# Filler memsets on the Pool queue among the row gathers of the ordered path, with a scratch tile for them

A Trainium2 kernel in Tile, reviewed for correctness before it was run.

## The reference

~~~python
import numpy as np
import jax
import jax.numpy as jnp
def _softmax(x, axis=-1):
    return jax.nn.softmax(x, axis=axis)
def _gelu(x):
    return jax.nn.gelu(x, approximate=True)
def _silu(x):
    return jax.nn.silu(x)
def _sigmoid(x):
    return jax.nn.sigmoid(x)
def _layernorm(x, axis=-1, eps=1e-05):
    m = jnp.mean(x, axis=axis, keepdims=True)
    v = jnp.var(x, axis=axis, keepdims=True)
    return (x - m) / jnp.sqrt(v + eps)
def _scatter_add(tgt, idx, src, axis=0):
    return tgt.at[idx].add(src)
def _segment_sum(src, seg, n):
    return jax.ops.segment_sum(src, seg, n)
kernel_name = 'mk_gnn_resnorm_d1_gnn_r8_859a8e'
def setup_inputs(seed: int=0):
    np.random.seed(seed)
    _w = jnp.asarray
    def _rec_inputs():
        import jax
        import jax.numpy as jnp
        _gk = jax.random.key(seed)
        x = -0.0003713 + 1 * jax.random.normal(jax.random.fold_in(_gk, 1), (12500, 128), jnp.float32)
        src = jax.random.randint(jax.random.fold_in(_gk, 2), (200000,), 0, 12500, jnp.int32)
        dst = jax.random.randint(jax.random.fold_in(_gk, 3), (200000,), 0, 12500, jnp.int32)
        _o = jnp.argsort(dst, stable=True)
        src = src[_o]
        dst = dst[_o]
        edge_type_8 = jax.random.randint(jax.random.fold_in(_gk, 12), (200000,), 0, 8, jnp.int32)
        return (x, src, dst, edge_type_8)
    x, src, dst, edge_type_8 = _rec_inputs()
    def _L0_gnn_setup():
        import jax, jax.numpy as jnp
        import numpy as np
        N_NODES = 12500
        N_EDGES = 200000
        HIDDEN = 128
        N_REL = 8
        N_BASES = 8
        N_LAYERS = 2
        def _rgcn_conv(x, src, dst, et, basis, comp, root, bias):
            W = jnp.einsum('rb,bio->rio', comp, basis)
            xw = jnp.einsum('ni,rio->nro', x, W)
            msgs = xw[src, et]
            seg = dst * N_REL + et
            summed = jax.ops.segment_sum(msgs, seg, num_segments=N_NODES * N_REL)
            cnt = jax.ops.segment_sum(jnp.ones((msgs.shape[0],), x.dtype), seg, num_segments=N_NODES * N_REL)
            mean = summed / jnp.maximum(cnt, 1.0)[:, None]
            agg = mean.reshape(N_NODES, N_REL, HIDDEN).sum(axis=1)
            return agg + x @ root + bias
        key = jax.random.key(seed)
        ks = jax.random.split(key, 8)
        x = jax.random.normal(ks[0], (N_NODES, HIDDEN), dtype=jnp.float32)
        edge_index = jax.random.randint(ks[1], (2, N_EDGES), 0, N_NODES, dtype=jnp.int64)
        edge_type = jax.random.randint(ks[2], (N_EDGES,), 0, N_REL, dtype=jnp.int64)
        s = 1.0 / np.sqrt(HIDDEN)
        basis = jax.random.normal(ks[3], (N_LAYERS, N_BASES, HIDDEN, HIDDEN), dtype=jnp.float32) * s
        comp = jax.random.normal(ks[4], (N_LAYERS, N_REL, N_BASES), dtype=jnp.float32) * (1.0 / np.sqrt(N_BASES))
        root = jax.random.normal(ks[5], (N_LAYERS, HIDDEN, HIDDEN), dtype=jnp.float32) * s
        bias = jnp.zeros((N_LAYERS, HIDDEN), dtype=jnp.float32)
        return {'x': x, 'edge_index': edge_index, 'edge_type': edge_type, 'basis': basis, 'comp': comp, 'root': root, 'bias': bias}
    _L0_gnn_all = _L0_gnn_setup()
    _L0_gnn_in = {k: v for k, v in _L0_gnn_all.items() if k in ('basis', 'comp', 'root', 'bias')}
    del _L0_gnn_all
    return {'x': x, 'src': src, 'dst': dst, 'edge_type_8': edge_type_8, 'L0_gnn_basis': _L0_gnn_in['basis'], 'L0_gnn_comp': _L0_gnn_in['comp'], 'L0_gnn_root': _L0_gnn_in['root'], 'L0_gnn_bias': _L0_gnn_in['bias']}
def reference(x, src, dst, edge_type_8, L0_gnn_basis, L0_gnn_comp, L0_gnn_root, L0_gnn_bias):
    import jax
    import jax.numpy as jnp
    def _L0_gnn_ref(x, edge_index, edge_type, basis, comp, root, bias):
        import jax, jax.numpy as jnp
        import numpy as np
        N_NODES = 12500
        N_EDGES = 200000
        HIDDEN = 128
        N_REL = 8
        N_BASES = 8
        N_LAYERS = 2
        def _rgcn_conv(x, src, dst, et, basis, comp, root, bias):
            W = jnp.einsum('rb,bio->rio', comp, basis)
            xw = jnp.einsum('ni,rio->nro', x, W)
            msgs = xw[src, et]
            seg = dst * N_REL + et
            summed = jax.ops.segment_sum(msgs, seg, num_segments=N_NODES * N_REL)
            cnt = jax.ops.segment_sum(jnp.ones((msgs.shape[0],), x.dtype), seg, num_segments=N_NODES * N_REL)
            mean = summed / jnp.maximum(cnt, 1.0)[:, None]
            agg = mean.reshape(N_NODES, N_REL, HIDDEN).sum(axis=1)
            return agg + x @ root + bias
        src, dst = (edge_index[0], edge_index[1])
        h = x
        for l in range(N_LAYERS):
            h_new = _rgcn_conv(h, src, dst, edge_type, basis[l], comp[l], root[l], bias[l])
            h_new = jax.nn.relu(h_new)
            h = h_new + h
        return h
    edge_index = jnp.stack([src, dst])
    x = _layernorm(x + _L0_gnn_ref(x, edge_index, edge_type_8, L0_gnn_basis, L0_gnn_comp, L0_gnn_root, L0_gnn_bias), axis=-1)
    return x
_drawn_inputs = setup_inputs
def setup_inputs(seed=0):
    import zlib
    import numpy as np
    out = dict(_drawn_inputs(seed))
    spreads = {'L0_gnn_bias': (0.0, 0.1)}
    factors = {}
    for name, (base, spread) in spreads.items():
        noise = np.random.default_rng([zlib.crc32(name.encode()), seed]).standard_normal(out[name].shape)
        drawn = base * np.exp(spread * noise) if base else spread * noise
        out[name] = jnp.asarray(drawn.astype(out[name].dtype))
    for name, factor in factors.items():
        out[name] = (out[name] * factor).astype(out[name].dtype)
    return out
~~~

## The kernel before

This version passed the check below.

Parts that the change does not touch are left out, as marked.

~~~python
from contextlib import ExitStack
import concourse.bass as bass
import concourse.tile as tile
from concourse import mybir
from concourse.masks import make_identity
from concourse._compat import with_exitstack
F32 = mybir.dt.float32
F16 = mybir.dt.float16
I32 = mybir.dt.int32
BF16 = mybir.dt.bfloat16
AF = mybir.ActivationFunctionType
ALU = mybir.AluOpType
AX = mybir.AxisListType
PSUM = bass.MemoryType.PSUM
DRAM = bass.MemoryType.DRAM
P_MAX = 128
@with_exitstack
def general_path(
    ctx: ExitStack,
    tc: tile.TileContext,
    x: bass.AP,
    src: bass.AP,
# ... lines 23 to 29 left out
):
    nc = tc.nc
    P = 128
    N, D = x.shape
    E = src.shape[0]
    L, NB = basis.shape[0], basis.shape[1]
    R = comp.shape[1]
    NT = (N + P - 1) // P
    G = 4
    NACC = 2
    T = -(-E // (P * G)) * G
    NG = T // G
    FULL = E // T
    TAIL = E - FULL * T
    ROWS = NT * P * R
    SPARE = N * R + R
    assert SPARE + P <= ROWS and D == P and FULL == P - 1 and R * NT <= 1024
    const = ctx.enter_context(tc.tile_pool(name="g_const", bufs=1))
    dram = ctx.enter_context(tc.tile_pool(name="g_dram", bufs=1, space=DRAM))
    src_i = const.tile([P, T], I32, name="src_i")
    key_f = const.tile([P, T], F32, name="key_f")
    lo_h = const.tile([P, T], F16, name="lo_h")
    hk_f = const.tile([P, T], F32, name="hk_f")
    pad0 = 96
    with tc.tile_pool(name="g_edges", bufs=1) as ep:
        dst_i = ep.tile([P, T], I32, name="dst_i")
        et_i = ep.tile([P, T], I32, name="et_i")
        for dst_t, a, fill in ((src_i, src, 0), (dst_i, dst, N), (et_i, et, 0)):
            nc.vector.memset(dst_t[pad0:P, TAIL:], fill)
            for p0, p1 in ((0, 112), (112, FULL)):
                nc.sync.dma_start(dst_t[p0:p1, :], a[p0 * T:p1 * T].rearrange("(p t) -> p t", t=T))
            nc.sync.dma_start(dst_t[FULL:P, :TAIL], a[FULL * T:E].rearrange("(p t) -> p t", p=1))
        ia = ep.tile([P, T], I32, name="ia")
        fa = ep.tile([P, T], F32, name="fa")
        etf = ep.tile([P, T], F32, name="etf")
# ... lines 65 to 69 left out
        ib = ep.tile([P, T], I32, name="ib")
        fb = ep.tile([P, T], F32, name="fb")
# ... lines 72 to 74 left out
    ident = const.tile([P, P], F32, name="ident")
    make_identity(nc, ident)
    jmp = const.tile([P, P], I32, name="jmp")
    nc.gpsimd.iota(jmp, pattern=[[1, P]], base=0, channel_multiplier=-1)
    earlier = const.tile([P, P], F32, name="earlier")
    nc.vector.tensor_scalar(earlier, jmp, 0.0, None, op0=ALU.is_lt)
    lo_io = const.tile([P, P], F16, name="lo_io")
    nc.gpsimd.iota(lo_io, pattern=[[1, P]], base=0, channel_multiplier=0,
                   allow_small_or_imprecise_dtypes=True)
    hk_io = const.tile([P, NT * R], F16, name="hk_io")
    nc.gpsimd.iota(hk_io, pattern=[[1, NT * R]], base=0, channel_multiplier=0,
                   allow_small_or_imprecise_dtypes=True)
    spare = const.tile([P, 1], F32, name="spare")
    nc.gpsimd.iota(spare, pattern=[[0, 1]], base=SPARE, channel_multiplier=1,
                   allow_small_or_imprecise_dtypes=True)
    eps = const.tile([P, 1], F32, name="eps")
    nc.vector.memset(eps, 1e-5)
    FREE = ROWS * D // P
    ZC = FREE // 14
    accs = [[dram.tile([ROWS, D], F32, name=f"acc{l}_{i}") for i in range(NACC)] for l in range(L)]
    h1_d = dram.tile([N, D], F32, name="h1_d")
# ... lines 96 to 100 left out
    w_sb = const.tile([P, L, R + 1, D], F32, name="w_sb")
    bias_sb = const.tile([P, L, D], F32, name="bias_sb")
    x_sb = const.tile([P, NT, D], F32, name="x_sb")
    h1_sb = const.tile([P, NT, D], F32, name="h1_sb")
    inv = const.tile([P, NT * R], F32, name="inv")
    idx = const.tile([P, T], I32, name="idx")
    def weights():
        with tc.tile_pool(name="g_wload", bufs=1) as wp:
            comp_sb = wp.tile([P, L * R * NB], F32, name="comp_sb")
# ... lines 110 to 113 left out
            for l in range(L):
                b_sb = wp.tile([P, NB, D], F32, name="b_sb")
# ... lines 116 to 125 left out
        NF = N // P
# ... lines 127 to 131 left out
    def edges(l, table, cnt):
        AHEAD = 3
        with ExitStack() as es:
            gp = es.enter_context(tc.tile_pool(name=f"g_gp{l}", bufs=AHEAD + 2))
            wk = es.enter_context(tc.tile_pool(name=f"g_wk{l}", bufs=2))
            pk_p = es.enter_context(tc.tile_pool(name=f"g_pk{l}", bufs=3, space=PSUM))
            pa_p = es.enter_context(tc.tile_pool(name=f"g_pa{l}", bufs=3, space=PSUM))
            rows = {}
            def gather(g):
                rows[g] = gp.tile([P, G, D], F32, name="rows")
                for j in range(G):
                    t = g * G + j
                    nc.gpsimd.indirect_dma_start(
                        out=rows[g][:, j, :], out_offset=None, in_=table,
                        in_offset=bass.IndirectOffsetOnAxis(ap=src_i[:, t:t + 1], axis=0))
            for g in range(min(AHEAD, NG)):
                gather(g)
            for g in range(NG):
                ts = slice(g * G, (g + 1) * G)
                pk = pk_p.tile([P, G, P], F32, name="pk")
# ... lines 152 to 154 left out
                same = wk.tile([P, G, P], F32, name="same", bufs=3)
                nc.vector.tensor_tensor(same, pk, key_f[:, ts].unsqueeze(2).to_broadcast([P, G, P]),
                                        op=ALU.is_equal)
                if l == 0:
                    dup = wk.tile([P, G, P], F32, name="dup")
                    nc.vector.tensor_tensor(dup, same, earlier[:, None, :].to_broadcast([P, G, P]),
                                            op=ALU.mult)
                    n_dup = wk.tile([P, G], F32, name="n_dup")
                    nc.vector.tensor_reduce(n_dup, dup, axis=AX.X, op=ALU.max)
                    off = wk.tile([P, G], F32, name="off")
# ... lines 165 to 167 left out
                    lo1 = wk.tile([P, G, P], F16, name="lo1")
# ... lines 169 to 171 left out
                    hk1 = wk.tile([P, G, NT * R], F16, name="hk1")
# ... lines 173 to 182 left out
                pa = pa_p.tile([P, G, D], F32, name="pa")
                for j in range(G):
                    nc.tensor.matmul(pa[:, j, :], same[:, j, :], xg[:, j, :], start=True, stop=True)
                sums = gp.tile([P, G, D], F32, name="sums")
# ... lines 187 to 189 left out
                for j in range(G):
                    t = g * G + j
                    nc.gpsimd.indirect_dma_start(
                        out=accs[l][t % NACC],
                        out_offset=bass.IndirectOffsetOnAxis(ap=idx[:, t:t + 1], axis=0),
                        in_=sums[:, j, :], in_offset=None, compute_op=ALU.add)
    def nodes(l, h_sb):
        last = l == L - 1
        with ExitStack() as es:
            sp = es.enter_context(tc.tile_pool(name=f"g_sp{l}", bufs=2))
            wk = es.enter_context(tc.tile_pool(name=f"g_nw{l}", bufs=2))
            pt_p = es.enter_context(tc.tile_pool(name=f"g_pt{l}", bufs=2, space=PSUM))
            po_p = es.enter_context(tc.tile_pool(name=f"g_po{l}", bufs=2, space=PSUM))
            for nt in range(NT):
# ... lines 204 to 206 left out
                for i in range(NACC):
                    si = sp.tile([P, R * D], F32, name=f"s{i}")
# ... lines 209 to 211 left out
                diag = wk.tile([P, R, P], F32, name="diag")
# ... lines 213 to 215 left out
                mT = wk.tile([P, R + 1, P], F32, name="mT")
                for r0 in range(0, R + 1, 4):
                    r1 = min(r0 + 4, R + 1)
                    pt = pt_p.tile([P, 4, P], F32, name=f"pt{r0}", bufs=2)
# ... lines 220 to 227 left out
                po = po_p.tile([P, D], F32, name="po")
                for r in range(R + 1):
                    nc.tensor.matmul(po[:n], mT[:, r, :n], w_sb[:, l, r, :], start=(r == 0), stop=(r == R))
                y = wk.tile([P, D], F32, name="y")
                nc.vector.tensor_add(y[:n], po[:n], bias_sb[:n, l, :])
                h_new = wk.tile([P, D], F32, name="h_new") if last else h1_sb[:, nt, :]
# ... lines 234 to 238 left out
                v = wk.tile([P, D], F32, name="v")
                nc.vector.tensor_add(v[:n], h_new[:n], x_sb[:n, nt, :])
                st = wk.tile([P, nc.vector.BN_STATS_DIM], F32, name="st")
                nc.vector.bn_stats(st[:n], v[:n])
                mv = wk.tile([P, nc.vector.BN_AGGR_DIM], F32, name="mv")
                nc.vector.bn_aggr(mv[:n], st[:n])
                rs = wk.tile([P, 1], F32, name="rs")
                nc.scalar.activation(rs[:n], mv[:n, 1:2], AF.Sqrt, bias=eps[:n])
                nc.vector.reciprocal(rs[:n], rs[:n])
                o = wk.tile([P, D], F32, name="o")
                nc.vector.tensor_scalar(o[:n], v[:n], mv[:n, 0:1], rs[:n], op0=ALU.subtract, op1=ALU.mult)
                nc.scalar.dma_start(out[n0:n0 + n, :], o[:n])
    with tc.tile_pool(name="g_cntp", bufs=1, space=PSUM) as cp:
        cnt = cp.tile([P, 2, 512], F32, name="cnt")
        with tc.tile_pool(name="g_zp", bufs=1) as zp:
            zeros = zp.tile([P, ZC], F32, name="zeros")
# ... lines 255 to 266 left out
class Plan:
    def __init__(self, tc, lanes):
        nc = tc.nc
        self.engines = {"PE": nc.tensor, "ACT": nc.scalar, "DVE": nc.vector, "POOL": nc.gpsimd, "SP": nc.sync}
        self.sems = {e: tc.alloc_semaphore(f"s_{e}") for e in self.engines}
        self.lanes = {}
        for kind, n in lanes.items():
            for i in range(n):
                self.sems[kind, i] = tc.alloc_semaphore(f"s_{kind}{i}")
# ... lines 276 to 339 left out
        self.seen[proc, at] = dict(known)
        if lane is not None:
            self.last[proc] = me
        self.ops.append((proc, at, eng, emit, waits))
    seen = None
    last = None
    banks = ("ps", "py", "po", "pt", "ct")
    def emit(self):
        value = {e: {a: i + 1 for i, a in enumerate(sorted(s))} for e, s in self.signals.items()}
        end = max(i for i, op in enumerate(self.ops) if op[2] == "SP")
        for i, (proc, at, eng, emit, waits) in enumerate(self.ops):
            if i == end:
                self.landed(False)
            for p, a in sorted(waits.items(), key=str):
                self.engines[eng].wait_ge(self.sems[p], value[p][a] if p in value else a)
            ins = emit()
            if proc != eng:
                for x in ins if isinstance(ins, list) else [ins]:
                    x.then_inc(self.sems[proc], 16)
            elif at in value[eng]:
                ins.then_inc(self.sems[eng], 1)
    def landed(self, stores):
        for p in self.last:
            if (p[0] in ("hw", "aq")) == stores:
                self.engines["SP"].wait_ge(self.sems[p], self.count[p])
class Ring:
    def __init__(self, pool, n, shape, dtype, name):
        self.name, self.at = name, 0
        self.tiles = n if pool is None else [pool.tile(shape, dtype, name=f"{name}{i}") for i in range(n)]
    def take(self):
        i = self.at
        self.at = (i + 1) % len(self.tiles)
        return self.tiles[i], (self.name, i)
@with_exitstack
def ordered_path(
    ctx: ExitStack,
    tc: tile.TileContext,
    bad: bass.AP,
    x: bass.AP,
    src: bass.AP,
    dst: bass.AP,
    et: bass.AP,
    basis: bass.AP,
    comp: bass.AP,
    root: bass.AP,
    bias: bass.AP,
    out: bass.AP,
):
    nc = tc.nc
    P = 128
    N, D = x.shape
    E = src.shape[0]
    L, NB = basis.shape[0], basis.shape[1]
    R = comp.shape[1]
    NT = (N + P - 1) // P
    K = P // R
    T = -(-E // P)
    LAST = E - (T - 1) * P
    B = -(-T // P)
    BF = T // P
    TL = T - BF * P
    Q = 8
    NQ = -(-T // Q)
    G = 8
    NG = -(-T // G)
    GB = P // G
    HALO = 48
    C = P + 2 * HALO
    W = P + HALO
    S4 = 4
    AHEAD = 5
    CLOSE = 2
    LATE = 6
    H = R // 2
    S = 8
    GN = P * S
    NX = -(-N // GN)
    HA = 24
    FIRST = 10
    TABLE = 50
    SOLO = 50
    FLAG = 100
    SOON = 16
    LAG = 3
    DONE = NT - 4
    FULL = NQ - 4
    assert D == P and R * K == P and B == BF + 1 and 1 < TL and LAST < P and BF % 4 == 0 and Q == G and N % 2 == 0
    assert FULL == NQ - 4
    main = slice(HALO, HALO + P)
    const = ctx.enter_context(tc.tile_pool(name="const", bufs=1))
    dram = ctx.enter_context(tc.tile_pool(name="dram", bufs=1, space=DRAM))
    psum = ctx.enter_context(tc.tile_pool(name="psum", bufs=1, space=PSUM))
    def keep(shape, dtype, name):
        return const.tile(shape, dtype, name=name)
    y_d = dram.tile([N * R, D], F32, name="y_d")
    w_d = dram.tile([L, R * D, D], F32, name="w_d")
    idx = keep([P, B * P], I32, "idx")
    idy = keep([P, B * P], I32, "idy")
    kr = keep([P, B * P], F32, "kr")
    w = keep([P, B * P], F32, "w")
    near = keep([P, B * P], F32, "near")
    pos = keep([P, B, 2 * R], F32, "pos")
    w_sb = keep([P, L, R + 1, D], F32, "w_sb")
    bias_t = keep([P, L], F32, "bias_t")
    eps = keep([P, 1], F32, "eps")
    ones = keep([P, 1], F32, "ones")
    ident = keep([P, P], F32, "ident")
    id_h = keep([P, P], F16, "id_h")
    jmp = keep([P, P], I32, "jmp")
    iota_f = keep([P, 2 * P], F32, "iota_f")
    part = keep([P, 1], I32, "part")
    over = {}
    at = HA * P
    def early(n, dtype, name, cells):
        nonlocal at
        over[name] = (at, at + n, cells)
        at += n
        return lambda arena: arena[:, over[name][0]:over[name][1]].bitcast(dtype)
    eq_f = [early(S4 * 4 * C // 2, F16, f"eq{i}", [("eq", i, s) for s in range(S4)]) for i in range(2)]
    low_f = early(4 * C, I32, "low", ["low"])
    key_f = early(4 * C // 2, F16, "key", ["key"])
    b_f = early(L * NB * D, F32, "b_sb", [("b_sb", l) for l in range(L)])
    src_f = early(B * P, I32, "src_i", [("src", b) for b in range(B)] + [("src", BF, 1), ("pad", "src")])
    tu_f = [early(4 * P, F32, f"tu{i}", [("tu", i)] + [("tu", i, b) for b in range(4)]) for i in range(3)]
    dx_f = early(B * C, I32, "dx", [("dx", b) for b in range(B)] + [("dx", 0, n) for n in (1, 2, 3)]
                 + [("dx", BF, 1), ("pad", "dx")])
    ex_f = early(B * C, I32, "ex", [("ex", b) for b in range(B)] + [("ex", 0, n) for n in (1, 2, 3)]
                 + [("ex", BF, 1), ("pad", "ex")])
    arena = keep([P, max(at, NT * P)], F32, "arena")
    hT = arena[:, :NT * P]
    dx, ex = (f(arena).rearrange("p (b c) -> p b c", b=B) for f in (dx_f, ex_f))
    src_i = src_f(arena).rearrange("p (b c) -> p b c", b=B)
    b_sb = b_f(arena).rearrange("p (l c) -> p l c", l=L)
    key = key_f(arena).rearrange("p (b c) -> p b c", b=4)
    low = low_f(arena).rearrange("p (b c) -> p b c", b=4)
    turns = Ring(None, [f(arena).rearrange("p (b c) -> p b c", b=4) for f in tu_f], None, None, "tu")
    eqs = Ring(None, [f(arena).rearrange("p (s b c) -> p s b c", s=S4, b=4) for f in eq_f], None, None, "eq")
    def h_cells(j):
        return [("h", j)] + [c for a, b, cells in over.values() if a < (j + 1) * P and b > j * P for c in cells]
    comp_sb = keep([P, L * R * NB], F32, "comp_sb")
    first = keep([P, B], F32, "first")
    mine = keep([P, GB], F32, "mine")
    base = keep([P, B, GB // 2, 2], F32, "base")
    small = {n: keep([P, 1], t, n) for n, t in (
        ("nb_i", I32), ("nb_n", F32), ("p_in", I32), ("p_inf", F32), ("p_g", I32), ("p_gf", F32),
        ("p_r", I32), ("p_rf", F32), ("p_b", I32), ("p_bf", F32))}
    pick = keep([P, NB + K], F32, "pick")
    mix = keep([P, L * R], F32, "mix")
    mixer = keep([P, L * R, K], F32, "mixer")
    sel = keep([P, G, K], F32, "sel")
    spread = keep([P, B, GB], F32, "spread")
    rows_r = Ring(const, AHEAD + 2, [P, Q, D], F32, "rows")
    dm_t = keep([P, 2, Q * 2 * P], F32, "dm")
    sT_r = Ring(const, 2, [P, R, G, K], F32, "sT")
    pl_r = Ring(const, 3, [P, 2 * P], F32, "pl")
    ys_r = Ring(const, 4, [P, D], F32, "ys")
    carry_r = Ring(const, 2, [P, P], F32, "carry")
    id_k = keep([P, P], F32, "id_k")
    id_r = keep([P, P], F32, "id_r")
    nfirst = keep([P, B], F32, "nfirst")
    yr_r = Ring(const, 2, [P, R, D], F32, "y_row")
    xg_r = Ring(const, 2, [P, S, D], F32, "x_g")
    wide_r = Ring(const, 2, [P, GN], F32, "wide")
    st_r = Ring(const, 2, [P, S, nc.vector.BN_STATS_DIM + nc.vector.BN_AGGR_DIM + 1], F32, "st")
    bank = psum.tile([P, 4 * P], I32, name="cols")
    cols = bank[:, :P].bitcast(F16)
    key_p = bank[:, P:P + 2 * W].bitcast(F16).rearrange("p (b c) -> p b c", b=4)
    s_b = [(psum.tile([P, 4, P], F32, name=f"s{i}"), ("ps", i)) for i in range(2)]
    y_full = (psum.tile([P, 4, P], F32, name="y"), ("py", 0))
    y_b = [(y_full[0][:, 0, :], y_full[1])]
    po_b = [(psum.tile([P, 4, P], F32, name=f"po{i}"), ("po", i)) for i in range(2)]
    pt_b = (psum.tile([P, 4, P], F32, name="pt"), ("pt", 0))
    ct_b = (psum.tile([P, 4, P], F32, name="ct"), ("ct", 0))
    y_b.append((ct_b[0][:, 0, :], ct_b[1]))
    fails = keep([P, B + 4], F32, "fails")
    fix = keep([P, 3], F32, "fix")
    fix_i = keep([P, 1], I32, "fix_i")
    real = keep([P, B], F32, "real")
    part_f = keep([P, 1], F32, "part_f")
    span = keep([P, B], F32, "span")
    lsp = keep([P, 2], F32, "lsp")
    off = keep([P, B], F32, "off")
    o2 = keep([P, B], F32, "o2")
    nb_f = keep([1, 1], F32, "nb_f")
    plan = Plan(tc, {"hw": 8, "aq": 4, "gq": 4})
    plan.seen, plan.last = {}, {}
    def vec(emit, reads=(), writes=()):
        plan.add("DVE", emit, reads, writes)
    def act(emit, reads=(), writes=()):
        plan.add("ACT", emit, reads, writes)
    def pe(emit, reads=(), writes=()):
        plan.add("PE", emit, reads, writes)
    def pool(emit, reads=(), writes=()):
        plan.add("POOL", emit, reads, writes)
    def load(out_t, in_t, reads=(), writes=(), q="SP"):
        e = nc.sync if q == "SP" else nc.scalar
        plan.add(q, lambda: e.dma_start(out_t, in_t), reads, writes, lane="hw" if q == "SP" else "aq")
    def copy(out_t, in_t, reads, writes):
        act(lambda: nc.scalar.activation(out_t, in_t, AF.Copy), reads, writes)
    def vcopy(out_t, in_t, reads, writes):
        vec(lambda: nc.vector.tensor_copy(out_t, in_t), reads, writes)
    def in_turn(emits):
        def emit():
            for e in emits:
                last = e()
            return last
        return emit
    rows_g = {}
    def floats(t, n):
        return t[:, n * P:(n + 1) * P]
    mixer_f = mixer.rearrange("p m k -> p (m k)")
    fix_rows, fix_dm = jmp.bitcast(F32), mixer_f
    fix_rows_c, fix_dm_c = ["jmp"], ["mixer"]
    y_done = [("y_d", j) for j in range(NT - 2)] + [("y_d", j, k) for j in (NT - 2, NT - 1) for k in (0, 1)]
    def gather(l, q):
        if q >= NQ:
            return
        t, cell = rows_r.take()
        rows_g[l, q] = (t, cell)
        ids = idx if l == 0 else idy
        b = q * Q // P
        reads = [("idy" if l else "idx", b)]
        if l == 0 and q == 0:
            reads = [("idx0", 0), ("idx0", Q // 2)]
        if l == 1 and q == 0:
            reads += y_done[:DONE]
        if l == 1 and q == SOON // Q:
            reads += y_done + ["fix_i"]
        table_t = x if l == 0 else y_d[:DONE * P * R, :] if q < SOON // Q else y_d
        fixes = l == 1 and q == SOON // Q
        def some(i0, i1):
            def emit():
                ins = []
                if fixes:
                    ins.append(nc.gpsimd.indirect_dma_start(
                        out=fix_rows, out_offset=None, in_=y_d,
                        in_offset=bass.IndirectOffsetOnAxis(ap=fix_i[:, 0:1], axis=0)))
                for i in range(i0, i1):
                    ins.append(nc.gpsimd.indirect_dma_start(
                        out=t[:, i - q * Q, :], out_offset=None, in_=table_t,
                        in_offset=bass.IndirectOffsetOnAxis(ap=ids[:, i:i + 1], axis=0)))
                return ins
            return emit
        i0, n = q * Q, in_quad(q)
        after = [("done", l)] if q >= NQ - LATE else []
        if q == NQ - 2:
            for h in range(2):
                plan.add("POOL", some(i0 + h * 4, i0 + h * 4 + 4), reads, [cell + (h,)], lane="gq", n=4, after=after)
        elif l == 1 and q == NQ - 1:
            for i in range(n):
                plan.add("POOL", some(i0 + i, i0 + i + 1), reads, [cell + (i,)], lane="gq", n=1, after=after)
        else:
            plan.add("POOL", some(i0, i0 + n), reads,
                     [cell + (0,), cell + (1,)] + (fix_rows_c if fixes else []), lane="gq",
                     n=n + fixes, after=after)
    def gathers(l, o):
        if o + AHEAD < NQ - LATE:
            gather(l, o + AHEAD)
        elif NQ - LATE <= o + CLOSE < NQ:
            gather(l, o + CLOSE)
        return o + CLOSE == NQ - 1
    def mixers():
        for op, val, a, f in ((ALU.logical_shift_right, 4, "p_b", "p_bf"), (ALU.bitwise_and, K - 1, "p_r", "p_rf")):
            vec(lambda op=op, val=val, a=a: nc.vector.tensor_single_scalar(small[a], part, val, op=op), ["part"], [a])
            vec(lambda a=a, f=f: nc.vector.tensor_copy(small[f], small[a]), [a], [f])
        vec(lambda: nc.vector.tensor_scalar(pick[:, :NB], iota_f[:, :NB], small["p_bf"], None, op0=ALU.is_equal),
            ["iota", "p_bf"], ["pick0"])
        vec(lambda: nc.vector.tensor_scalar(pick[:, NB:NB + K], iota_f[:, :K], small["p_rf"], None, op0=ALU.is_equal),
            ["iota", "p_rf"], ["pick1"])
        c3 = comp_sb.rearrange("p (m b) -> p m b", b=NB)
        vec(lambda: nc.vector.tensor_tensor(c3, c3, pick[:, None, :NB].to_broadcast([P, L * R, NB]), op=ALU.mult),
            ["pick0"], ["comp"])
        vec(lambda: nc.vector.tensor_reduce(mix, c3, axis=AX.X, op=ALU.add), ["comp"], ["mix"])
        vec(lambda: nc.vector.tensor_tensor(mixer, mix.unsqueeze(2).to_broadcast([P, L * R, K]),
                                            pick[:, None, NB:NB + K].to_broadcast([P, L * R, K]), op=ALU.mult),
            ["mix", "pick1"], ["mixer"])
    def weights(l, banks):
        o, oc = yr_r.tiles[l], ("y_row", l)
        of = o.rearrange("p r d -> p (r d)")
        for h in range(2):
            b, bc = banks[h]
            pe(lambda b=b, h=h: nc.tensor.matmul(b.rearrange("p t d -> p (t d)"),
                                                 mixer[:, l * R:(l + 1) * R, :].rearrange("p r k -> p (r k)"),
                                                 b_sb[:, l, h * 4 * P:(h + 1) * 4 * P], start=True, stop=True),
               ["mixer", ("b_sb", l)], [bc])
            copy(of[:, h * 4 * P:(h + 1) * 4 * P], b.rearrange("p t d -> p (t d)"), [bc], [oc + (h,)])
        load(w_d[l].rearrange("(p i) o -> p (i o)", i=R), of, [oc + (0,), oc + (1,)], [("w_d", l)])
        load(w_sb[:, l, :R, :], w_d[l].rearrange("(r i) o -> i r o", r=R), [("w_d", l)], [("w", l, r) for r in range(R)])
    def rows(a, t0, n, c0, c1):
        return bass.AP(tensor=a.tensor, offset=a.offset + t0 * P + c0, ap=[[P, n], [1, c1 - c0]])
    def blocks(a, b0, b1, c0, c1):
        return bass.AP(tensor=a.tensor, offset=a.offset + b0 * P * P + c0,
                       ap=[[P, P], [P * P, b1 - b0], [1, c1 - c0]])
    groups = [(0, 1)] + [(b, min(b + 4, B)) for b in range(1, B, 4)]
    def load_ends(b0, b1):
        for q, a, t, nm in (("ACT", dst, dx, "dx"), ("SP", et, ex, "ex")):
            load(t[:, b0:min(b1, BF), :], blocks(a, b0, min(b1, BF), -HALO, P + HALO), [],
                 [(nm, b) for b in range(b0, min(b1, BF))], q)
            if b1 == B:
                load(t[:TL - 1, BF, :], rows(a, BF * P, TL - 1, -HALO, P + HALO), [("pad", nm)], [(nm, BF)], q)
                load(t[TL - 1:TL, BF, :HALO + LAST], rows(a, T - 1, 1, -HALO, LAST), [("pad", nm)],
                     [(nm, BF, 1)], q)
    def ends(nm, b0, b1):
        return [(nm, b) for b in range(b0, b1)] + ([(nm, BF, 1)] if b1 == B else [])
    def start():
        for q, t in (("SP", 0), ("ACT", Q // 2)):
            load(idx[:, t:t + Q // 2], bass.AP(tensor=src.tensor, offset=src.offset + t * P,
                                               ap=[[1, P], [P, Q // 2], [1, 1]]), [], [("idx0", t)], q)
        load(src_i[:, 0, :], rows(src, 0, P, 0, P), [], [("src", 0)], "ACT")
        pool(lambda: nc.gpsimd.iota(jmp, pattern=[[1, P]], base=0, channel_multiplier=-1), [], ["jmp"])
        pool(lambda: nc.gpsimd.iota(part, pattern=[[0, 1]], base=0, channel_multiplier=1), [], ["part"])
        pool(lambda: nc.gpsimd.iota(iota_f, pattern=[[1, 2 * P]], base=0, channel_multiplier=0,
                                    allow_small_or_imprecise_dtypes=True), [], ["iota"])
        pool(lambda: nc.gpsimd.iota(dx[:, BF, :], pattern=[[1, C]], base=N - (TL - 1) * P - HALO - LAST,
                                    channel_multiplier=P), [], [("pad", "dx")])
        vec(lambda: nc.vector.memset(dx[0:1, 0, :HALO], -1), [], [("dx", 0)])
        vec(lambda: nc.vector.memset(ex[0:1, 0, :HALO], R), [], [("ex", 0)])
        vec(lambda: nc.vector.memset(src_i[:, BF, :], 0), [], [("pad", "src")])
        vec(lambda: nc.vector.memset(ex[:, BF, :], R), [], [("pad", "ex")])
        vec(lambda: nc.vector.tensor_scalar(ident, jmp, 0.0, None, op0=ALU.is_equal), ["jmp"], ["ident"])
        for q, a, t, nm in (("ACT", dst, dx, "dx"), ("SP", et, ex, "ex")):
            load(t[0:1, 0, HALO:], rows(a, 0, 1, 0, P + HALO), [], [(nm, 0, 1)], q)
            load(t[1:113, 0, :], rows(a, 1, 112, -HALO, P + HALO), [], [(nm, 0, 2)], q)
            load(t[113:P, 0, :], rows(a, 113, P - 113, -HALO, P + HALO), [], [(nm, 0, 3)], q)
        load(src_i[:, 1:BF, :], blocks(src, 1, BF, 0, P), [], [("src", b) for b in range(1, BF)])
        load(src_i[:TL - 1, BF, :], rows(src, BF * P, TL - 1, 0, P), [("pad", "src")], [("src", BF)])
        load(src_i[TL - 1:TL, BF, :LAST], rows(src, T - 1, 1, 0, LAST), [("pad", "src")], [("src", BF, 1)])
        load(comp_sb, bass.AP(tensor=comp.tensor, offset=comp.offset, ap=[[0, P], [1, L * R * NB]]), [],
             ["comp"], "ACT")
        load(b_sb[:, 0], basis[0].rearrange("b (h i) o -> (b h) (i o)", i=R), [], [("b_sb", 0)])
        load_ends(*groups[1])
        for l in range(L):
            load(w_sb[:, l, R, :], root[l], [], [("w", l, R)], "ACT")
        for l in range(L):
            load(bias_t[:, l:l + 1], bass.AP(tensor=bias.tensor, offset=bias.offset + l * D, ap=[[1, P], [1, 1]]), [],
                 [("bias_t", l)], "ACT")
        load(b_sb[:, 1], basis[1].rearrange("b (h i) o -> (b h) (i o)", i=R), [], [("b_sb", 1)])
        for g in groups[2:]:
            load_ends(*g)
    def turned(by, dst_t, name, src_t, src_c, b0, b1, skip=0):
        pt, pc = pt_b
        nb = b1 - b0
        def emit():
            for b in range(nb):
                last = nc.tensor.transpose(pt[:, b, :], src_t[:, b, :], ident)
            return last
        pe(emit, [src_c, "ident"], [pc])
        o = dst_t[:, b0 * P + skip:b1 * P]
        i = pt[:, :nb, :].rearrange("p b t -> p (b t)")[:, skip:]
        cells = [(name, b) for b in range(b0, b1)]
        if by == "ACT":
            copy(o, i, [pc], cells)
        else:
            vec(lambda: nc.vector.tensor_copy(o, i), [pc], cells)
    def turned_sum(by, dst_t, name, parts, b0, b1):
        pt, pc = pt_b
        nb = b1 - b0
        def emit():
            for b in range(nb):
                for i, (t, _, m, _) in enumerate(parts):
                    last = nc.tensor.matmul(pt[:, b, :], t[:, b, :], m, start=(i == 0), stop=(i == len(parts) - 1))
            return last
        pe(emit, [c for _, cs, _, mc in parts for c in cs + [mc]], [pc])
        o = dst_t[:, b0 * P:b1 * P]
        i = pt[:, :nb, :].rearrange("p b t -> p (b t)")
        cells = [(name, b) for b in range(b0, b1)]
        if by == "ACT":
            copy(o, i, [pc], cells)
        else:
            vec(lambda: nc.vector.tensor_copy(o, i), [pc], cells)
    def sources(b0, b1):
        t, c = turns.take()
        vec(lambda: nc.vector.tensor_copy(t[:, :b1 - b0, :], src_i[:, b0:b1, :]), ends("src", b0, b1), [c])
        turned("DVE", idx, "idx", t, c, b0, b1, Q if b0 == 0 else 0)
    between, behind, checked = [], [], []
    def counts(i, alone=False):
        b0, b1 = groups[i]
        bs = slice(b0, b1)
        nb = b1 - b0
        dxc = ends("dx", b0, b1) + ([("dx", 0, n) for n in (1, 2, 3)] if b0 == 0 else [])
        exc = ends("ex", b0, b1) + ([("ex", 0, n) for n in (1, 2, 3)] if b0 == 0 else [])
        if b1 == B:
            dxc.append(("pad", "dx"))
            exc.append(("pad", "ex"))
        ct, cc = ct_b
# ... lines 725 to 948 left out
    def onehot(l, q, g=None):
        if l == 1:
            for p in range(q - LAG, FULL if q == FULL + 1 else q - LAG + 1):
                if 0 <= p < FULL and p not in pl:
                    slot_place(p)
            plan.mark("DVE")
        if l == 1 and q < FULL:
            slot_hots(q)
            plan.mark("DVE")
# ... lines 958 to 1319 left out
    def last_norm(i):
# ... lines 1321 to 1326 left out
        A, M = nc.vector.BN_STATS_DIM, nc.vector.BN_AGGR_DIM
# ... lines 1328 to 1343 left out
    def norm(n):
# ... lines 1345 to 1348 left out
        A, M = nc.vector.BN_STATS_DIM, nc.vector.BN_AGGR_DIM
# ... lines 1350 to 1391 left out
    def load_flag():
        engines = {"PE": mybir.EngineType.PE, "ACT": mybir.EngineType.Activation, "DVE": mybir.EngineType.DVE,
                   "POOL": mybir.EngineType.Pool, "SP": mybir.EngineType.SP}
        def emit():
            _, (plan.redo,) = nc.values_load_multi_w_load_instructions(
# ... lines 1397 to 1613 left out
    for q in range(NQ):
        near_end = q >= FULL
        if q == FLAG:
            load_flag()
        plan.lazy = not near_end
        k = sup(q)
        if gathers(1, q):
            pool(lambda: nc.gpsimd.drain())
        opens, last = opened_by(q)
        if opens and q >= FULL:
            acc[k] = acc_b[k % 2]
        if q == NQ - 1:
# ... lines 1626 to 1642 left out
        late = q - LAG
        if q < FULL:
            slot_sums(q)
            if late >= 0:
                place_sums(late, sup(late), *opened_by(late))
        if q == FULL:
            closed(late - 1)
            for p in range(late, FULL):
                place_sums(p, sup(p), *opened_by(p))
                closed(p)
                ended()
        if q >= FULL:
            add_rows(q, k, opens, last)
        onehot(1, q + 2)
        if q < FULL - 1:
            opening(late + 2)
        elif q >= FULL:
            opening(q + 2)
        if todo:
            todo.pop(0)()
        for i in range(2):
# ... lines 1664 to 1671 left out
            if not near_end:
                break
        if q == FULL - 1:
            for p in range(late + 2, FULL + 2):
                opening(p)
        while near_end and todo:
# ... lines 1678 to 1692 left out
):
    nc = tc.nc
    flag = ctx.enter_context(tc.tile_pool(name="flag", bufs=1))
    bad = flag.tile([1, 1], I32, name="bad")
    plan = ordered_path(tc, bad, x, src, dst, et, basis, comp, root, bias, out)
    every = [mybir.EngineType.PE, mybir.EngineType.Activation, mybir.EngineType.DVE, mybir.EngineType.Pool,
             mybir.EngineType.SP]
    tc.mark_branch_hint_location("redo", "LikelyTaken", every)
    with tc.tile_critical(sync_engine=mybir.EngineType.Pool):
        plan.emit()
    with tc.If(plan.redo > 0, label="redo"):
# ... lines 1704 to 1708 left out
_INS = ["x", "src", "dst", "edge_type_8", "L0_gnn_basis", "L0_gnn_comp", "L0_gnn_root", "L0_gnn_bias"]
_OUTS = [((12500, 128), "float32")]
def kernel(**inputs):
    import numpy as _np
    import concourse.bacc as _bacc
    import concourse.tile as _tile
    from concourse import mybir as _mybir
    from concourse.bass_utils import run_bass_kernel_spmd as _run
    nc = _bacc.Bacc("TRN2", target_bir_lowering=False, num_devices=1)
    arrays, args = {}, []
    for name in _INS:
        a = _np.ascontiguousarray(inputs[name])
        arrays[f"in_{name}_dram"] = a
        args.append(nc.dram_tensor(f"in_{name}_dram", a.shape, _mybir.dt.from_np(a.dtype), kind="ExternalInput").ap())
    for i, (shape, dtype) in enumerate(_OUTS):
        dt = _mybir.dt.from_np(_np.dtype(dtype))
        args.append(nc.dram_tensor(f"out_{i}_dram", shape, dt, kind="ExternalOutput").ap())
    with _tile.TileContext(nc) as tc:
# ... lines 1727 to 1731 left out
~~~

## The change

The change paces the indirect gathers that the Pool engine issues in both layers. A small scratch tile, `blank`, is viewed as bytes, and a zero memset of 64, 160 or 240 bytes per partition follows each gather in selected stretches of the edge list. In one later stretch, four full-width memsets follow each group of gathers. The filler carries no data and no semaphore, so only the spacing of the gathers on the Pool queue changes.

~~~diff
--- before.py
+++ after.py
@@ -479,8 +479,9 @@
     comp_sb = keep([P, L * R * NB], F32, "comp_sb")
     first = keep([P, B], F32, "first")
     mine = keep([P, GB], F32, "mine")
     base = keep([P, B, GB // 2, 2], F32, "base")
+    blank = keep([P, 64], F32, "blank")
     small = {n: keep([P, 1], t, n) for n, t in (
         ("nb_i", I32), ("nb_n", F32), ("p_in", I32), ("p_inf", F32), ("p_g", I32), ("p_gf", F32),
         ("p_r", I32), ("p_rf", F32), ("p_b", I32), ("p_bf", F32))}
     pick = keep([P, NB + K], F32, "pick")
@@ -544,8 +545,9 @@
                 last = e()
             return last
         return emit
     rows_g = {}
+    bytes_t = blank.bitcast(mybir.dt.uint8)
     def floats(t, n):
         return t[:, n * P:(n + 1) * P]
     mixer_f = mixer.rearrange("p m k -> p (m k)")
     fix_rows, fix_dm = jmp.bitcast(F32), mixer_f
@@ -577,8 +579,14 @@
                 for i in range(i0, i1):
                     ins.append(nc.gpsimd.indirect_dma_start(
                         out=t[:, i - q * Q, :], out_offset=None, in_=table_t,
                         in_offset=bass.IndirectOffsetOnAxis(ap=ids[:, i:i + 1], axis=0)))
+                    n = (0, 64, 160, 240, 0, 0)[q // 32] if q < FULL else 0
+                    if n:
+                        nc.gpsimd.memset(bytes_t[:, :n], 0)
+                if q // 32 == 4:
+                    for i in range(4):
+                        nc.gpsimd.memset(bytes_t, 0)
                 return ins
             return emit
         i0, n = q * Q, in_quad(q)
         after = [("done", l)] if q >= NQ - LATE else []
~~~

## The check

The check is the build for the chip, then a run in the instruction-level simulator with its race detector on. The run must end, and the outputs must be finite and agree with the reference within bounds. The ways it can end:

A. it passes
B. a data race: two accesses to the same memory (SBUF, PSUM or DRAM) that nothing orders, a PSUM bank conflict among them
C. a semaphore race: a wait that different increments can meet, or an increment or clear that is not ordered with a wait and can change what the wait sees
D. deadlock or hang: instructions wait on each other for ever, whether the build finds the cycle, the simulator stops, or the run times out
E. NaN or inf turns up in an output or on the way
F. wrong values: finite, but they differ from the reference by more than the check allows
G. a read of memory that was never written or still holds another tile's data, or an access out of bounds
H. the build refuses the kernel: no space, an operand or instruction that the hardware rules do not allow, or a check of the builder such as low-precision accumulation
I. the chip stops the program with an error

## The review, before the run

**What is touched.** One new SBUF tile, `blank = keep([P, 64], F32, "blank")`, and its view `bytes_t`. Only `nc.gpsimd.memset` writes it, and no visible line reads it. The hazards are therefore the order of the writes among themselves, space, semaphore counts and Python scoping.

**Table index.** E = 200000 gives T = 1563, NQ = 196 and FULL = 192. The six-entry tuple is indexed by `q // 32` only `if q < FULL`. The largest such q is 191 and 191 // 32 = 5, so the index is in range. For q = 192 to 195 the quotient is 6, but the conditional never indexes. `q // 32 == 4` covers q = 128 to 159, where n is 0.

**Scoping.** `n` inside `emit` is a local of `emit` and is assigned before use. The `n` of `gather`, from `i0, n = q * Q, in_quad(q)`, is not changed, so `n=n + fixes` still counts DMAs. `q` is a parameter of `gather`, so each closure keeps its own. The second `for i in range(4)` runs after the gathers are built.

**Semaphores.** `plan.emit` adds 16 per element of the returned list: `for x in ins if isinstance(ins, list) else [ins]`. The memsets are not appended to `ins`, so each lane receives the same total as before. They carry no wait and cannot block anything. Waits are placed before `emit()`, so the filler only delays later Pool work. No new cycle appears.

**Write after write on `blank`.** There are 3 × 32 × 8 × 2 = 1536 single memsets and 32 × 4 × 2 = 256 in groups of four. All are on Pool inside `tc.tile_critical`, with no semaphore between them. The Trainium skill, in GPSIMD Engine Reference, says core k serves its own 16 partitions and warns about reading what a different core wrote. Here the same core rewrites the same partitions with the same zero, in queue order, and nothing reads them. A detector that demanded a semaphore even for same-queue overwrites would object, but there is no value hazard.

**Reuse after the ordered path.** The fallback may reuse these bytes. The last memset is in layer 1 at q = 159. Later Pool work and `nc.gpsimd.drain()`, near the end of layer 1, come after it on the same queue, and the critical section syncs on Pool.

**Space.** This place deserves the least trust. The visible `keep` and `Ring` tiles, with `blank`, sum to 53,038 words per partition. The largest items are the arena at 19,072, the five index arrays at 8,320, the rows ring at 7,168 and `dm` at 4,096.

Rounding each tile to 32 bytes adds 154 words, and the `bad` flag adds 8. The total is 53,200 words, or 212,800 bytes. The Trainium skill, in SBUF — State Buffer, leaves about 208 KiB on trn2, which is 212,992 bytes. The new 256 bytes fit with little to spare, provided the omitted lines allocate almost nothing more. Using a byte view and four memsets of 256 rather than one of 1024 suggests a size chosen for the space left.

**Operands.** `blank.bitcast(uint8)` makes [128, 256], and slices reach at most 256. Whole-tile bitcasts (`jmp.bitcast(F32)`) and size-changing ones (`bank[:, :P].bitcast(F16)`) already occur. One-byte elements have no alignment limit, and Pool touches no PSUM here.

**Reads and numerics.** `blank` feeds nothing. The gather destinations, offsets, tables and `after` conditions are unchanged, so outputs should match the version that passed.

**Timing.** DVE may wait longer for the shared port, and gathers arrive later. Consumers still wait on the lane semaphores.

Chances: A 85%, B 5%, C 1%, D 1%, E 0.5%, F 0.5%, G 1%, H 5.5%, I 0.5%.

Forecast: A

## The result

The version failed with a data race.

~~~text
RaceCondition: Single-core race (core 0)
WRITE(blank_89) without proper synchronization with prior op WRITE(blank_89) which is Pool instruction #267, but this WRITE is only synchronized with Pool instructions through #9.
Prior Instruction I-2818 :  PL Memset out=[dt.uint8@blank_89_set:[[256, 128], [1, 64]]] mode=Const constant=0 
Current Instruction I-2822 :  PL Memset out=[dt.uint8@blank_89_set:[[256, 128], [1, 64]]] mode=Const constant=0 
~~~

## The repair

A later version passed the same check. Against the failing version:

~~~diff
--- before.py
+++ after.py
@@ -474,19 +474,18 @@
     low = low_f(arena).rearrange("p (b c) -> p b c", b=4)
     turns = Ring(None, [f(arena).rearrange("p (b c) -> p b c", b=4) for f in tu_f], None, None, "tu")
     eqs = Ring(None, [f(arena).rearrange("p (s b c) -> p s b c", s=S4, b=4) for f in eq_f], None, None, "eq")
     def h_cells(j):
         return [("h", j)] + [c for a, b, cells in over.values() if a < (j + 1) * P and b > j * P for c in cells]
     comp_sb = keep([P, L * R * NB], F32, "comp_sb")
     first = keep([P, B], F32, "first")
     mine = keep([P, GB], F32, "mine")
     base = keep([P, B, GB // 2, 2], F32, "base")
-    blank = keep([P, 64], F32, "blank")
     small = {n: keep([P, 1], t, n) for n, t in (
         ("nb_i", I32), ("nb_n", F32), ("p_in", I32), ("p_inf", F32), ("p_g", I32), ("p_gf", F32),
         ("p_r", I32), ("p_rf", F32), ("p_b", I32), ("p_bf", F32))}
     pick = keep([P, NB + K], F32, "pick")
     mix = keep([P, L * R], F32, "mix")
     mixer = keep([P, L * R, K], F32, "mixer")
     sel = keep([P, G, K], F32, "sel")
     spread = keep([P, B, GB], F32, "spread")
     rows_r = Ring(const, AHEAD + 2, [P, Q, D], F32, "rows")
@@ -540,19 +539,18 @@
     def vcopy(out_t, in_t, reads, writes):
         vec(lambda: nc.vector.tensor_copy(out_t, in_t), reads, writes)
     def in_turn(emits):
         def emit():
             for e in emits:
                 last = e()
             return last
         return emit
     rows_g = {}
-    bytes_t = blank.bitcast(mybir.dt.uint8)
     def floats(t, n):
         return t[:, n * P:(n + 1) * P]
     mixer_f = mixer.rearrange("p m k -> p (m k)")
     fix_rows, fix_dm = jmp.bitcast(F32), mixer_f
     fix_rows_c, fix_dm_c = ["jmp"], ["mixer"]
     y_done = [("y_d", j) for j in range(NT - 2)] + [("y_d", j, k) for j in (NT - 2, NT - 1) for k in (0, 1)]
     def gather(l, q):
         if q >= NQ:
             return
@@ -576,22 +574,21 @@
                     ins.append(nc.gpsimd.indirect_dma_start(
                         out=fix_rows, out_offset=None, in_=y_d,
                         in_offset=bass.IndirectOffsetOnAxis(ap=fix_i[:, 0:1], axis=0)))
                 for i in range(i0, i1):
                     ins.append(nc.gpsimd.indirect_dma_start(
                         out=t[:, i - q * Q, :], out_offset=None, in_=table_t,
                         in_offset=bass.IndirectOffsetOnAxis(ap=ids[:, i:i + 1], axis=0)))
                     n = (0, 64, 160, 240, 0, 0)[q // 32] if q < FULL else 0
                     if n:
-                        nc.gpsimd.memset(bytes_t[:, :n], 0)
+                        nc.gpsimd.nop(cycle_cnt=n)
                 if q // 32 == 4:
-                    for i in range(4):
-                        nc.gpsimd.memset(bytes_t, 0)
+                    nc.gpsimd.nop(cycle_cnt=960)
                 return ins
             return emit
         i0, n = q * Q, in_quad(q)
         after = [("done", l)] if q >= NQ - LATE else []
         if q == NQ - 2:
             for h in range(2):
                 plan.add("POOL", some(i0 + h * 4, i0 + h * 4 + 4), reads, [cell + (h,)], lane="gq", n=4, after=after)
         elif l == 1 and q == NQ - 1:
             for i in range(n):
~~~

## Which parts matter

Each of these was run through the same check:

- only the part of the repair at lines 585 to 588 (from `nc.gpsimd.memset(bytes_t[:, :n], 0)`) of the failing version: passed the check

## Why

**The fault.** The change adds two writers of one small tile and orders none of their writes:

`nc.gpsimd.memset(bytes_t[:, :n], 0)`

`nc.gpsimd.memset(bytes_t, 0)`

`bytes_t` is a view of the single tile `blank`, and every memset starts at its first byte. Any two of them overlap on all partitions.

**Why nothing orders them.** In the ordered path `Plan` supplies the synchronization, from the cells that each `plan.add` call names. The gather's call names `reads` and the row cells `cell + (0,), cell + (1,)`. It names no cell for `blank`, so the plan cannot know that `blank` is written.

The memsets also sit inside one `emit` closure. `Plan.emit` places all its waits before `ins = emit()`, so naming a cell alone could not have put a wait between two memsets of one call. Afterwards it attaches increments only to what is returned: `x.then_inc(self.sems[proc], 16)`. The memsets are not appended to `ins`, so they carry no increment of their own and no wait names them. Only their place on the Pool queue remains, and the detector does not accept that as an order between two writes.

**The message.** Both accesses have the pattern `[[256, 128], [1, 64]]`, which is 64 bytes on 128 partitions. In the tuple `(0, 64, 160, 240, 0, 0)` that width belongs to q = 32 to 63. The prior write is called Pool instruction #267, and the current one is known to follow Pool instructions only through #9.

The numbers fit the first two memsets of layer 0. Groups 0 to 31 issue 32 × 8 = 256 gathers, and the first gather of q = 32 is the 257th. About ten other Pool instructions before the first memset would give #267. `start` shows four iotas; the others are not identified here, so this count stays unproved.

**The repair.** The part at lines 585 to 588 replaces both kinds of memset, with `nc.gpsimd.nop(cycle_cnt=n)` and `nc.gpsimd.nop(cycle_cnt=960)`. Run alone, it passed the check. A nop has no memory operand, so no pair of accesses is left to order. This removes the race itself and does not hide it from the detector.

Deleting `blank` and `bytes_t` is tidying. The run with only the nop part left both lines in place and passed.

**What is not settled.** No run shows whether the nops space the gathers as the memsets would have. The tool names one pair, so later pairs (160 and 240 bytes, the groups of four, layer 1) are expected to race by the same reasoning but were not reported. Keeping the memsets with a completion semaphore and a wait between each two of them might also pass; that is not run.

## On a chip

Probably only the checker objects: all the writes store the same zero, and no visible line reads `blank`. The Trainium skill's GPSIMD Engine Reference says each core serves its own 16 partitions and finishes its share of one instruction before starting the next, so overlapping memsets rewrite the same bytes in order. No chip run is shown.

## The review in hindsight

The review found the right pair of accesses and then dismissed it: "A detector that demanded a semaphore even for same-queue overwrites would object, but there is no value hazard." The check asks whether anything orders two accesses to the same memory, not whether the value could come out wrong. Equal values and the lack of a reader answered a different question.

It also took "in queue order" as enough. The page it cited says that completion gates only what waits on the instruction's semaphore. The review itself had noted that the memsets are not appended to `ins` and that there is "no semaphore between them", and it drew from this that the counts were unchanged and that nothing could block. The same facts mean that no wait proves one memset complete before the next.

The code showed this before any run. The other visible Pool writes declare their target, as in `[], ["jmp"]`, while the gather's `plan.add` names no cell for `blank`.

The review placed its least trust in SBUF space. The tool reported a race and no refusal for space.

## What to carry to other kernels

When filler or pacing work writes memory, treat the scratch tile like any other buffer: two writes on one engine with no semaphore between them were reported as a race, though both stored zero. In a kernel with hand-planned synchronization, check that each added Vector, Scalar or GpSimd instruction's target is declared, that its completion can be waited for, and that a wait or an explicit drain stands between it and the next write of the same bytes, also inside one emitted group. If only delay is wanted, an instruction without a memory operand avoids the question; here the nops passed.
